# Evacuation of the last two PSUM regions, and the degree and degree-power chain that follows it

A Trainium2 kernel in raw Bass, reviewed for correctness before it was run.

## The reference

~~~python
import numpy as np
import jax
import jax.numpy as jnp
def _softmax(x, axis=-1):
    return jax.nn.softmax(x, axis=axis)
def _gelu(x):
    return jax.nn.gelu(x, approximate=True)
def _silu(x):
    return jax.nn.silu(x)
def _sigmoid(x):
    return jax.nn.sigmoid(x)
def _layernorm(x, axis=-1, eps=1e-05):
    m = jnp.mean(x, axis=axis, keepdims=True)
    v = jnp.var(x, axis=axis, keepdims=True)
    return (x - m) / jnp.sqrt(v + eps)
def _scatter_add(tgt, idx, src, axis=0):
    return tgt.at[idx].add(src)
def _segment_sum(src, seg, n):
    return jax.ops.segment_sum(src, seg, n)
kernel_name = 'mk_gnn_resnorm_d2_gnn_r8_ab39b9'
def setup_inputs(seed: int=0):
    np.random.seed(seed)
    _w = jnp.asarray
    def _rec_inputs():
        import jax
        import jax.numpy as jnp
        _gk = jax.random.key(seed)
        x = -0.0002928 + 1 * jax.random.normal(jax.random.fold_in(_gk, 1), (1024, 512), jnp.float32)
        src = jax.random.randint(jax.random.fold_in(_gk, 2), (16384,), 0, 1024, jnp.int32)
        dst = jax.random.randint(jax.random.fold_in(_gk, 3), (16384,), 0, 1024, jnp.int32)
        _o = jnp.argsort(dst, stable=True)
        src = src[_o]
        dst = dst[_o]
        edge_weight = jax.random.uniform(jax.random.fold_in(_gk, 12), (16384,), jnp.float32, 0.0, 0.999994)
        return (x, src, dst, edge_weight)
    x, src, dst, edge_weight = _rec_inputs()
    def _L0_gnn_setup():
        import jax, jax.numpy as jnp
        import numpy as np
        N_NODES = 1024
        D_MODEL = 512
        N_LAYERS = 2
        N_EDGES = 32768
        LEAKY_SLOPE = 0.01
        def _normalized_adj(edge_index, edge_weights, num_nodes):
            A = jnp.zeros((num_nodes, num_nodes), dtype=edge_weights.dtype)
            A = A.at[edge_index[0], edge_index[1]].add(edge_weights)
            deg = jnp.sum(A, axis=1)
            dinv = jnp.where(deg > 0, deg ** (-0.5), 0.0)
            return dinv[:, None] * A * dinv[None, :]
        key = jax.random.key(seed)
        ks = jax.random.split(key, 6)
        x = jax.random.normal(ks[0], (N_NODES, D_MODEL), dtype=jnp.float32)
        edge_weights = jax.random.uniform(ks[1], (N_EDGES,), dtype=jnp.float32)
        edge_index = jax.random.randint(ks[2], (2, N_EDGES), 0, N_NODES, dtype=jnp.int64)
        scale = 0.02
        W_gcn = jax.random.normal(ks[3], (N_LAYERS, D_MODEL, D_MODEL), dtype=jnp.float32) * scale
        b_gcn = jnp.zeros((N_LAYERS, D_MODEL), dtype=jnp.float32)
        W_mlp = jax.random.normal(ks[4], (N_LAYERS, D_MODEL, D_MODEL), dtype=jnp.float32) * scale
        b_mlp = jnp.zeros((N_LAYERS, D_MODEL), dtype=jnp.float32)
        return {'x': x, 'edge_weights': edge_weights, 'W_gcn': W_gcn, 'b_gcn': b_gcn, 'W_mlp': W_mlp, 'b_mlp': b_mlp, 'edge_index': edge_index}
    _L0_gnn_all = _L0_gnn_setup()
    _L0_gnn_in = {k: v for k, v in _L0_gnn_all.items() if k in ('W_gcn', 'b_gcn', 'W_mlp', 'b_mlp')}
    del _L0_gnn_all
    def _L1_gnn_setup():
        import jax, jax.numpy as jnp
        import numpy as np
        N_NODES = 6250
        def _gcn_conv(x, row, col, W, b, n_nodes):
            h = x @ W
            deg = jax.ops.segment_sum(jnp.ones(col.shape[0], x.dtype), col, num_segments=n_nodes)
            dis = jnp.where(deg > 0, jax.lax.rsqrt(deg), 0.0)
            norm = dis[row] * dis[col]
            msg = h[row] * norm[:, None]
            out = jax.ops.segment_sum(msg, col, num_segments=n_nodes)
            return out + b
        key = jax.random.key(seed)
        k1, k2, k3, k4 = jax.random.split(key, 4)
        N, E, FIN, FH = (N_NODES, 100000, 512, 512)
        x = jax.random.normal(k1, (N, FIN), dtype=jnp.float32)
        edge_index = jax.random.randint(k2, (2, E), 0, N, dtype=jnp.int64)
        W1 = jax.random.normal(k3, (FIN, FH), dtype=jnp.float32) * (1.0 / np.sqrt(FIN))
        b1 = jnp.zeros((FH,), jnp.float32)
        W2 = jax.random.normal(k4, (FH, FH), dtype=jnp.float32) * (1.0 / np.sqrt(FH))
        b2 = jnp.zeros((FH,), jnp.float32)
        return {'x': x, 'edge_index': edge_index, 'W1': W1, 'b1': b1, 'W2': W2, 'b2': b2}
    _L1_gnn_all = _L1_gnn_setup()
    _L1_gnn_in = {k: v for k, v in _L1_gnn_all.items() if k in ('W1', 'b1', 'W2', 'b2')}
    del _L1_gnn_all
    return {'x': x, 'src': src, 'dst': dst, 'edge_weight': edge_weight, 'L0_gnn_W_gcn': _L0_gnn_in['W_gcn'], 'L0_gnn_b_gcn': _L0_gnn_in['b_gcn'], 'L0_gnn_W_mlp': _L0_gnn_in['W_mlp'], 'L0_gnn_b_mlp': _L0_gnn_in['b_mlp'], 'L1_gnn_W1': _L1_gnn_in['W1'], 'L1_gnn_b1': _L1_gnn_in['b1'], 'L1_gnn_W2': _L1_gnn_in['W2'], 'L1_gnn_b2': _L1_gnn_in['b2']}
def reference(x, src, dst, edge_weight, L0_gnn_W_gcn, L0_gnn_b_gcn, L0_gnn_W_mlp, L0_gnn_b_mlp, L1_gnn_W1, L1_gnn_b1, L1_gnn_W2, L1_gnn_b2):
    import jax
    import jax.numpy as jnp
    def _L0_gnn_ref(x, edge_weights, W_gcn, b_gcn, W_mlp, b_mlp, edge_index):
        import jax, jax.numpy as jnp
        import numpy as np
        N_NODES = 1024
        D_MODEL = 512
        N_LAYERS = 2
        N_EDGES = 32768
        LEAKY_SLOPE = 0.01
        def _normalized_adj(edge_index, edge_weights, num_nodes):
            A = jnp.zeros((num_nodes, num_nodes), dtype=edge_weights.dtype)
            A = A.at[edge_index[0], edge_index[1]].add(edge_weights)
            deg = jnp.sum(A, axis=1)
            dinv = jnp.where(deg > 0, deg ** (-0.5), 0.0)
            return dinv[:, None] * A * dinv[None, :]
        N = x.shape[0]
        A_norm = _normalized_adj(edge_index, edge_weights, N)
        h = x
        for l in range(W_gcn.shape[0]):
            h = A_norm @ h
            h = h @ W_gcn[l] + b_gcn[l]
            h = jax.nn.leaky_relu(h @ W_mlp[l] + b_mlp[l], negative_slope=LEAKY_SLOPE)
        return h
    def _L1_gnn_ref(x, edge_index, W1, b1, W2, b2):
        import jax, jax.numpy as jnp
        import numpy as np
        N_NODES = 6250
        def _gcn_conv(x, row, col, W, b, n_nodes):
            h = x @ W
            deg = jax.ops.segment_sum(jnp.ones(col.shape[0], x.dtype), col, num_segments=n_nodes)
            dis = jnp.where(deg > 0, jax.lax.rsqrt(deg), 0.0)
            norm = dis[row] * dis[col]
            msg = h[row] * norm[:, None]
            out = jax.ops.segment_sum(msg, col, num_segments=n_nodes)
            return out + b
        n = x.shape[0]
        loops = jnp.arange(n, dtype=edge_index.dtype)
        row = jnp.concatenate([edge_index[0], loops])
        col = jnp.concatenate([edge_index[1], loops])
        h = _gcn_conv(x, row, col, W1, b1, n)
        h = jax.nn.relu(h)
        return _gcn_conv(h, row, col, W2, b2, n)
    edge_index = jnp.stack([src, dst])
    x = _layernorm(x + _L0_gnn_ref(x, edge_weight, L0_gnn_W_gcn, L0_gnn_b_gcn, L0_gnn_W_mlp, L0_gnn_b_mlp, edge_index), axis=-1)
    x = _layernorm(x + _L1_gnn_ref(x, edge_index, L1_gnn_W1, L1_gnn_b1, L1_gnn_W2, L1_gnn_b2), axis=-1)
    return x
_drawn_inputs = setup_inputs
def setup_inputs(seed=0):
    import zlib
    import numpy as np
    out = dict(_drawn_inputs(seed))
    spreads = {'L0_gnn_b_gcn': (0.0, 0.1),
     'L0_gnn_b_mlp': (0.0, 0.1),
     'L1_gnn_b1': (0.0, 0.1),
     'L1_gnn_b2': (0.0, 0.1)}
    factors = {'edge_weight': 8.0, 'L0_gnn_W_gcn': 4.571}
    for name, (base, spread) in spreads.items():
        noise = np.random.default_rng([zlib.crc32(name.encode()), seed]).standard_normal(out[name].shape)
        drawn = base * np.exp(spread * noise) if base else spread * noise
        out[name] = jnp.asarray(drawn.astype(out[name].dtype))
    for name, factor in factors.items():
        out[name] = (out[name] * factor).astype(out[name].dtype)
    return out
~~~

## The kernel before

This version passed the check below.

Parts that the change does not touch are left out, as marked.

~~~python
from contextlib import ExitStack
import concourse.bass as bass
from concourse import mybir
F32 = mybir.dt.float32
F32R = mybir.dt.float32r
BF16 = mybir.dt.bfloat16
I32 = mybir.dt.int32
U8 = mybir.dt.uint8
ALU = mybir.AluOpType
ACT = mybir.ActivationFunctionType
AX = mybir.AxisListType
P = 128
BANK = 512
SLOPE = 0.01
EPS = 1e-5
WINDOW = 12
REGION = 52
PITCH = 64
SLACK = 16
G = 16
R = 2
def gnn_resnorm(nc, x, src, dst, weight, wg, bg, wm, bm, w1, b1, w2, b2, out):
    N, D = x.shape
    E = src.shape[0]
    NB = N // P
    KD = D // P
    CH = E // P
    HALF = NB // 2
    COLS = NB * WINDOW
    NR = -(-(N - WINDOW + 1) // REGION)
    PER = E // N
    assert D == BANK and CH == P and N == 2 * BANK and NB == 8 and KD == 4 and CH * PER == N * PER * CH // N
    STEP = N // CH
# ... lines 34 to 37 left out
    AHEAD = 5
    LATE_END = NR - 1 - AHEAD
    BOUNDARIES = [(1, 4), (5, 8), (9, 12), (13, 14), (15, 16), (17, 17), (18, 19)]
# ... lines 41 to 46 left out
    NBATCH = len(BATCHES)
    SHARED = {5: {40: 16}, 7: {66: 8, 73: 8}}
    batch_of = {b: n for n, (b, _) in enumerate(BATCHES)}
    with ExitStack() as ctx:
        start = (nc.sbuf_base + 31) // 32 * 32
        KB = 1024
        ADJ, ATH, B1, B2, WA, WB, SM = (start + k * KB for k in (0, 64, 96, 128, 160, 176, 192))
        SIZES = {F32: 4, F32R: 4, I32: 4, BF16: 2}
# ... lines 55 to 110 left out
        again(B2, 16 * KB)
        late_ends = at("late_ends", B2, [P, 2, NB, NR - 1 - LATE_END, WINDOW], F32)
        again(B2)
        bias_rows = at("bias_rows", B2, [3, D], F32)
# ... lines 115 to 149 left out
        bias_bc = at("bias_bc", SM, [P, D], F32)
        deg_acc = at("deg_acc", SM, [P, NB, REGION], F32)
        LAST = len(BOUNDARIES) - 1
        SUMMED = BOUNDARIES[LAST - 1][1] + 1
        LATE = cursor[SM]
        ramp4 = at("ramp4", SM, [P, 4, P], BF16)
        tables = at("tables", SM, [P, 5, CH, R], BF16)
        src_i = at("src_i", SM, [P, P], I32)
        w_e = at("w_e", SM, [P, P], F32)
        dst_f = at("dst_f", SM, [P, P], F32)
        ramp = at("ramp", SM, [P, P], F32)
        dst_i = at("dst_i", SM, [P, P], I32)
        hi_i = at("hi_i", SM, [P, P], I32)
        lo_i = at("lo_i", SM, [P, P], I32)
        hi_f = at("hi_f", SM, [P, P], F32)
        lo_f = at("lo_f", SM, [P, P], F32)
        rel_f = at("rel_f", SM, [P, P], F32)
        col_f = at("col_f", SM, [P, P], F32)
        w_rest = at("w_rest", SM, [P, P], F32)
        assert cursor[SM] <= nc.sbuf_usable_end, (cursor[SM], nc.sbuf_usable_end)
        cursor[SM] = LATE
        tmp = at("tmp", SM, [P, 3, BANK], F32)
        col_scale = at("col_scale", SM, [P, N], F32)
        assert cursor[SM] <= nc.sbuf_usable_end
        cursor[SM] = LATE
        cnt_sums = at("cnt_sums", SM, [P, N], F32)
        used = [0]
        def columns(n):
            used[0] += n
            assert used[0] <= 200
            return small[:, used[0] - n:used[0]]
        deg, dinv, dis, power = columns(8), columns(8), columns(8), columns(8)
        deg_pos, deg_safe, deg1 = columns(8), columns(8), columns(8)
        deg_most, deg_last = columns(8), columns(8)
        bias_t, b1_t = columns(4), columns(4)
        stats, mean_var, rstd, shift = columns(12), columns(4), columns(4), columns(2)
        pidx, base_low, base_high, base = columns(1), columns(1), columns(1), columns(1)
        over_high, over_low, spill, off, off_sum = columns(1), columns(1), columns(1), columns(1), columns(1)
        ones_col = columns(1)
        bounds, jumps, jumped = columns(NR - 1), columns(NR - 1), columns(NR - 1)
        max_row = small[0:1, 199:200]
        psum = ctx.enter_context(nc.psum_tensor("psum", [P, 8, BANK], F32))
        flat_bytes = psum.rearrange("p b n -> p (b n)").bitcast(U8)
        WIDE = (4, 5, 6, 7)
        ring = []
        fillers = {3: [("wgt0", 0, 0, KD)], 10: [("wgt0", 1, 0, KD), ("wgt0", 2, 0, KD)], 15: [("wgt0", 3, 0, KD)],
                   27: [("wc0", 0, 0, KD)], 31: [("wc0", 1, 0, KD), ("prep", 4, 0, KD)], 34: [("wc0", 2, 0, 2)],
                   40: [("wc0", 2, 2, KD), ("wc0", 3, 0, 2)], 47: [("wc0", 3, 2, KD), ("bias0", 0, 0, KD)],
                   53: [("biasb0", 0, 0, KD), ("wgt1", 0, 0, KD), ("wgt1", 1, 0, KD)],
                   60: [("wgt1", 2, 0, KD), ("wgt1", 3, 0, KD)], 66: [("bias1", 0, 0, KD)],
                   73: [("biasb1", 0, 0, KD), ("wc1", 0, 0, 2)], 79: [("wc1", 0, 2, KD)], 86: [("wc1", 1, 0, 2)],
                   92: [("wc1", 1, 2, KD)], 99: [("wc1", 2, 0, 2)], 105: [("wc1", 2, 2, 3)], 112: [("wc1", 2, 3, KD)],
                   CH - 1: [("wc1", 3, 0, KD)]}
        stops = sorted(set(closing) | set(fillers))
        filling = [(name, i) for c in sorted(fillers) for name, i, k0, k1 in fillers[c] if k1 == KD]
        loads = {15: [16], 31: [32], 47: [48, 64], 73: [80], 86: [96], 105: [112]}
        ring += [("prep", 0, 5), ("prep", 1, 6), ("prep", 2, 7), ("prep", 3, 4)]
        n_fill = [0]
        def in_ring(name, i, banks):
            ring.append((name, i, banks[n_fill[0] % len(banks)]))
            n_fill[0] += 1
        for name, i in filling:
            in_ring(name, i, WIDE)
        for j in range(NB):
# ... lines 214 to 224 left out
        def bank(name, i=0):
            return psum[:, place[(name, i)], :]
        def sets_made(n):
            return sum(4 if m in SHARED else 5 for m in range(n + 1))
        def buffer_of(n):
            return max(0, n - 2) % 3
        def first_of(n):
            return BATCHES[n][0] if n < 3 else 0
        ends_of = [b + n - 1 for b, n in BATCHES]
        def batch_is_used(eng, n):
            if ends_of[n] in closing:
                eng.wait_ge(region_done, closing.index(ends_of[n]) + 1)
            else:
                eng.wait_ge(batch_used, sum(1 for c in ends_of[:n + 1] if c not in closing))
        def copies(r):
            return sum(4 if q % 2 else 2 for q in range(r + 1))
        def ends_at(kind, b0, b1):
            if b0 > LATE_END:
                return late_ends[:, kind, :, b0 - LATE_END - 1:b1 - LATE_END, :]
            return bass.AP(tensor=(cnt if kind else adj), offset=REGION * (b0 + AHEAD) + WINDOW,
                           ap=[[NB * N, P], [N, NB], [REGION, b1 + 1 - b0], [1, WINDOW]])
        sem = lambda name: ctx.enter_context(nc.semaphore(name))
        dst_in, src_in, w_in = sem("dst_in"), sem("src_in"), sem("w_in")
# ... lines 248 to 260 left out
        made, scaled, batch_used = sem("made"), sem("scaled"), sem("batch_used")
        region_done, head_added, evacuated = sem("region_done"), sem("head_added"), sem("evacuated")
        summed, deg_summed, deg_made = sem("summed"), sem("deg_summed"), sem("deg_made")
        adj_ready = sem("adj_ready")
        gen_ready, gen_done, gen_added, gen_step = sem("gen_ready"), sem("gen_done"), sem("gen_added"), sem("gen_step")
        gen_turned = sem("gen_turned")
        deg_ready, pow_ready, dinv_ready = sem("deg_ready"), sem("pow_ready"), sem("dinv_ready")
        wm_high_ready, wm_low_ready = sem("wm_high_ready"), sem("wm_low_ready")
        bg_high, bg_split = sem("bg_high"), sem("bg_split")
# ... lines 270 to 323 left out
        def _(pool):
# ... lines 325 to 328 left out
            pool.iota(base_high, [[0, 1]], base=SLACK, channel_multiplier=STEP, **loose).then_inc(consts, 1)
            pool.iota(bounds, [[REGION, NR - 1]], base=REGION, channel_multiplier=0, **loose).then_inc(consts, 1)
            pool.memset(jumps[:, 0::2], float(2 * BANK - REGION)).then_inc(consts, 1)
            pool.memset(jumps[:, 1::2], float(-2 * BANK - REGION)).then_inc(consts, 1)
            pool.iota(ramp4[:], [[0, 4], [1, P]], base=0, channel_multiplier=0, **loose).then_inc(consts, 1)
            pool.memset(none[:], 0.0).then_inc(consts, 1)
# ... lines 335 to 347 left out
            def sum_regions(n):
                pool.wait_ge(head_added, 2 * n + 1)
                region = lambda r: adj[:, :, REGION * r:REGION * (r + 1)]
                for r in range(BOUNDARIES[n - 1][1] + 1 if n else 1, BOUNDARIES[n][1] + 1):
                    if r > 1:
                        pool.wait_ge(summed, r - 1)
                    pool.tensor_tensor(deg_acc[:], region(0) if r == 1 else deg_acc[:], region(r), ALU.add)\
                        .then_inc(summed, 1)
            split_bg(0)
            sum_regions(0)
            split_bg(1)
            for n in range(1, LAST):
                sum_regions(n)
            pool.wait_ge(deg_ready, 1)
            to_power(deg_safe, dinv, NB)
            def add_loops(counts, read):
                diag = bass.AP(tensor=counts, offset=0, ap=[[NB * N, P], [N + P, NB], [1, P]])
                pool.tensor_tensor(diag, diag.bitcast(F32), ident[:].unsqueeze(1).broadcast_to([P, NB, P]),
                                   ALU.add).then_inc(diag_added, 1)
                pool.wait_ge(diag_added, 1)
                pool.tensor_tensor(cnt_sums[:], read[:, 0, :], read[:, 1, :], ALU.add).then_inc(sums_added, 1)
                for h in range(2, NB):
                    pool.wait_ge(sums_added, h - 1)
                    pool.tensor_tensor(cnt_sums[:], cnt_sums[:], read[:, h, :], ALU.add).then_inc(sums_added, 1)
            pool.wait_ge(adj_ready, 1)
            pool.wait_ge(evacuated, copies(NR - 1))
            pool.wait_ge(x_low_made, NB)
            uncovered = pool.value_load(flags[0:1, 0:1], min_val=0, max_val=1)
            with pool.If(uncovered > 0):
                add_loops(cnt_all, cnt_all[:])
            with pool.Else():
                add_loops(cnt, cnt[:].bitcast(F32))
            pool.wait_ge(taken["deg1"], 1)
            to_power(deg1, dis, NB)
# ... lines 382 to 388 left out
            for b in range(NB):
                pool.wait_ge(x1_low_made, NB)
                pool.tensor_tensor(xs[:, b, :], xs[:, b, :], bias_bc[:], ALU.add).then_inc(rested, 1)
            for b in range(NB):
                to_rstd(b, NB + b + 1)
        @block.scalar
        def _(act):
            def copy(dest, source, **kw):
                return act.activation(dest, source, ACT.Copy, **kw)
            act.wait_ge(prep_done, 1)
            copy(tables[:, 0], bank("prep", 0)[:, 0:P].unsqueeze(2).broadcast_to([P, P, R])).then_inc(low_ready, 1)
            act.wait_ge(prep_done, 2)
            copy(tables[:, 2], bank("prep", 1)[:, 0:P].unsqueeze(2).broadcast_to([P, P, R]))\
                .then_inc(first_term_ready, 1)
            act.wait_ge(prep_done, 4)
            copy(tables[:, 1], bank("prep", 3)[:, 0:P].unsqueeze(2).broadcast_to([P, P, R])).then_inc(column_ready, 1)
            act.wait_ge(rest_ready, 1)
            copy(tables[:, 3], w_rest[:].unsqueeze(2).broadcast_to([P, P, R])).then_inc(second_term_ready, 1)
            def split_wm(l, ks):
                act.wait_ge(wm_next_in if l else wm_in, 16)
                if l == 1:
                    act.wait_ge(done["bias0"], 1)
                for k in ks:
                    copy(wm_high[:, k, :], (wm_next if l else wm_raw)[:, k, :]).then_inc(wm_high_ready, 1)
            def evacuate(r):
                d0 = REGION * r
                slot = psum[:, 2 * (r % 2):2 * (r % 2) + 2, :].rearrange("p k (h d) -> p k h d", d=PITCH)
                act.wait_ge(region_done, r + 1)
                if r % 2 == 0:
                    d1 = min(d0 + PITCH, N)
                else:
                    d1 = min(d0 + REGION, N)
                for n, (b0, b1) in enumerate(BOUNDARIES):
                    if b0 + AHEAD == r:
                        act.wait_ge(head_added, 2 * (n + 1))
                lead = WINDOW if r % 2 else 0
                copy(adj[:, :, d0 + lead:d1], slot[:, 0, :, lead:d1 - d0]).then_inc(evacuated, 1)
                copy(cnt[:, :, d0 + lead:d1], slot[:, 1, :, lead:d1 - d0]).then_inc(evacuated, 1)
                if r % 2:
                    last = min(r + 1, NR - 1)
                    for kind in range(2):
                        ends = bass.AP(tensor=psum, offset=(2 * (r % 2) + kind) * BANK,
                                       ap=[[8 * BANK, P], [PITCH, NB], [REGION, last + 1 - r], [1, WINDOW]])
                        copy(ends_at(kind, r, last), ends).then_inc(evacuated, 1)
            def scale_columns(n, first, count):
                act.wait_ge(last_term_ready, 1)
                act.wait_ge(made, sets_made(n - 1) + 2)
                buf, own = buffer_of(n), first_of(n)
                for j in range(first, first + count):
                    copy(hot[buf][:, 3, own + j, :], hot[buf][:, 0, own + j, :],
                         scale=last_term[:, BATCHES[n][0] + j:BATCHES[n][0] + j + 1]).then_inc(scaled, 1)
            def upper_fill(name, i):
                act.wait_ge(done[name], i + 1)
                if name.startswith("biasb"):
                    if name == "biasb0":
                        copy(bias_t, bank(name)[:, 0:KD]).then_inc(taken[name], 1)
                    else:
                        copy(bias_bc[:], bank(name)).then_inc(taken[name], 1)
                elif name.startswith("bias"):
                    if name == "bias1":
                        act.wait_ge(done["biasb0"], 1)
                    copy(bias_rows[0:2, :], bank(name)[0:2, :]).then_inc(taken[name], 1)
                else:
                    dest = {"wgt0": wgt_high, "wgt1": wgt_high, "wc0": wca_high, "wc1": wcb_high}[name]
                    copy(dest[:, i, :], bank(name, i)).then_inc(high_made[name], 1)
            for c in stops:
                if c in closing:
                    evacuate(closing.index(c))
                for name, i, k0, k1 in fillers.get(c, []):
                    if k1 == KD and name != "prep":
                        upper_fill(name, i)
                for n, parts in SHARED.items():
                    if c in parts:
                        scale_columns(n, sum(v for k, v in parts.items() if k < c), parts[c])
                if c == 3:
                    split_wm(0, range(3))
                if c == closing[0]:
                    split_wm(0, range(3, KD))
                if c == 47:
                    split_wm(1, range(KD))
            def upper_at(name, h, j):
                act.wait_ge(done[name], j + 1)
                if name == "at" and j == 0:
                    act.wait_ge(done["wc1"], KD)
                copy(at_high[:, h * HALF:(h + 1) * HALF, j * P:(j + 1) * P],
                     bank(name, j).rearrange("p (b n) -> p b n", b=HALF)).then_inc(high_made[name], 1)
            def upper_x(j):
                if j == 0:
                    act.wait_ge(x_in, 16)
                    act.wait_ge(dinv_ready, 1)
                copy(x_high[:, j, :], x_raw[:, j, :], scale=dinv[:, j:j + 1]).then_inc(x_high_made, 1)
            upper_at("at", 0, 0)
            for j in range(NB):
                upper_x(j)
                if j + 1 < NB:
                    upper_at("at", 0, j + 1)
            for j in range(NB):
                upper_at("at_b", 1, j)
            for f in range(KD):
                act.wait_ge(done["g1_a"], f + 1)
                copy(g1_high[:, f, 0:BANK], bank("g1_a", f)).then_inc(high_made["g1_a"], 1)
            for f in range(KD):
                act.wait_ge(done["g1_b"], f + 1)
                copy(g1_high[:, f, BANK:], bank("g1_b", f)).then_inc(high_made["g1_b"], 1)
            def bias_row(n):
                act.wait_ge(taken["h1"], n + 1)
                act.activation(tmp[:, n % 3, :], tmp[:, n % 3, :], ACT.Identity,
                               bias=bias_t[:, n % KD:n % KD + 1]).then_inc(h1_biased, 1)
            def upper_row(n):
                h, f = divmod(n, KD)
                act.wait_ge(leaked, n + 1)
                copy(h1_high[:, f, h * BANK:(h + 1) * BANK], tmp[:, n % 3, :]).then_inc(row_high, 1)
            for n in range(2 * KD):
                bias_row(n)
# ... lines 503 to 505 left out
            for i in range(NB):
                act.wait_ge(done["y1"], i + 1)
                copy(y1_high[:, i, :], bank("y1", i), scale=dinv[:, i:i + 1]).then_inc(high_made["y1"], 1)
            for i in range(NB):
                act.wait_ge(shift_ready, i + 1)
                act.activation(xs[:, i, :], tmp[:, i % 3, :], ACT.Identity, bias=shift[:, i % 2:i % 2 + 1],
                               scale=rstd[:, 2 * (i % 2) + 1:2 * (i % 2) + 2]).then_inc(x1_ready, 1)
                act.wait_ge(x1_ready, i + 1)
                copy(x1_high[:, i, :], xs[:, i, :], scale=dis[:, i:i + 1]).then_inc(x1_high_made, 1)
            act.wait_ge(w1_in, 16)
            for k in range(KD):
                copy(w1_high[:, k, :], w1_raw[:, k, :]).then_inc(w1_high_made, 1)
            act.wait_ge(w2_in, 16)
            for k in range(KD):
                copy(w2_high[:, k, :], w2_raw[:, k, :]).then_inc(w2_high_made, 1)
            for n in range(2 * KD):
                h, f = divmod(n, KD)
                act.wait_ge(done["g2"], n + 1)
                copy(g2_high[:, f, h * BANK:(h + 1) * BANK], bank("g2", n)).then_inc(high_made["g2"], 1)
            act.wait_ge(b1_in, 16)
            for n in range(2 * KD):
# ... lines 527 to 530 left out
                act.wait_ge(h3_biased, n + 1)
                copy(h3_high[:, f, h * BANK:(h + 1) * BANK], row).then_inc(row_high, 1)
            for i in range(NB):
                act.wait_ge(done["y3"], i + 1)
                copy(y3_high[:, i, :], bank("y3", i), scale=dis[:, i:i + 1]).then_inc(high_made["y3"], 1)
        @block.tensor
        def _(pe):
            order = {(name, i): n for n, (name, i, _) in enumerate(ring)}
            def claim(name, i=0):
                b = place[(name, i)]
                for other, k, c in reversed(ring[:order[(name, i)]]):
                    if c == b:
                        if other == "prep":
                            if k in (0, 3):
                                pe.wait_ge(low_ready if k == 0 else column_ready, 1)
                            elif k == 1:
                                pe.wait_ge(weights_ready, 3)
                            else:
# ... lines 549 to 582 left out
            def load_offsets(c0):
                own = regs[c0 % (2 * G):c0 % (2 * G) + G]
                pe.load(own, off_row[0:1, c0:c0 + G])
                for j, r in enumerate(own):
                    offsets[c0 + j] = pe.snap(r, min_val=0, max_val=4 * (2 * BANK + REGION - 1),
                                              guaranteed_mod_val=0, out_of_modulus=4)
            def window(c, kind):
                return flat_bytes[:, bass.ds(offsets[c] + 4 * kind * BANK, 4 * BANK)].bitcast(F32)\
                    .rearrange("p (h d) -> p h d", d=PITCH)[:, :, 0:WINDOW]
            def clear(r):
                if r >= 2:
                    pe.wait_ge(evacuated, copies(r - 2))
                zeros = ramp4[:].rearrange("p q c -> p (q c)")
                for kind in range(2):
# ... lines 597 to 663 left out
            for c in range(CH):
# ... lines 665 to 672 left out
                if c in closing:
                    ins.then_inc(region_done, 1)
                elif c in ends_of:
                    ins.then_inc(batch_used, 1)
# ... lines 677 to 697 left out
            def turn_adjacency(name, h, j):
                if name == "at":
                    last = min(NR - 1, (P * (j + 1) - 1) // REGION)
                    pe.wait_ge(head_added, 2 * (1 + min(n for n, (_, b1) in enumerate(BOUNDARIES) if b1 >= last)))
                turn(claim(name, j), [adj[:, hb, j * P:(j + 1) * P] for hb in range(h * HALF, (h + 1) * HALF)])\
                    .then_inc(done[name], 1)
# ... lines 704 to 713 left out
            for j in range(3):
                turn_adjacency("at", 0, j)
            pe.wait_ge(evacuated, copies(NR - 1))
            for j in range(NB):
                pe.wait_ge(low_made["at"], j + 1)
# ... lines 719 to 814 left out
        def _(dve):
# ... lines 816 to 844 left out
            after(b)
            dve.tensor_tensor(off, off_sum, base, ALU.add).then_inc(edge_ready, 1)
            after(a)
            dve.wait_ge(edge_ready, 2)
            dve.scalar_tensor_tensor(out=col_f[:], in0=hi_f[:], scalar=float(WINDOW), in1=rel_f[:],
                                     op0=ALU.mult, op1=ALU.add).then_inc(edge_ready, 1)
            dve.wait_ge(prep_done, 3)
            dve.tensor_scalar(off_row[:], bank("prep", 2)[0:1, 0:P], 4.0, None, ALU.mult).then_inc(off_ready, 1)
# ... lines 853 to 873 left out
            def check_windows():
# ... lines 875 to 879 left out
                dve.scalar_tensor_tensor(out=spill, in0=over_low, scalar=-1.0, in1=over_high,
                                         op0=ALU.mult, op1=ALU.max).then_inc(spill_ready, 1)
            def take_flag():
                dve.wait_ge(prep_done, 5)
# ... lines 884 to 890 left out
                after(a)
                a = then(dve.tensor_tensor(step_row[:], step_row[:], bank("prep", 4)[0:1, 0:P], ALU.max))
                after(a)
                a = then(dve.tensor_reduce(max_row, step_row[:], AX.X, ALU.max))
                after(a)
                dve.tensor_scalar(flags[0:1, 0:1], max_row, 0.0, None, ALU.is_gt).then_inc(flag_ready, 1)
            dve.wait_ge(consts, 8)
            dve.wait_ge(low_ready, 1)
# ... lines 899 to 905 left out
            dve.wait_ge(second_term_ready, 1)
            dve.tensor_tensor(tables[:, 4], w_rest[:].unsqueeze(2).broadcast_to([P, P, R]), tables[:, 3],
                              ALU.subtract).then_inc(weights_ready, 3)
            make(0, 3)
            dve.tensor_tensor(last_term[:], w_rest[:], tables[:, 3, :, 0], ALU.subtract).then_inc(last_term_ready, 1)
            dve.wait_ge(weights_ready, 3)
            make(0, 4)
            def add_ends(n):
                b0, b1 = BOUNDARIES[n]
                dve.wait_ge(evacuated, copies(b1))
                for kind, sums in enumerate((adj, cnt)):
                    into = bass.AP(tensor=sums, offset=REGION * b0,
                                   ap=[[NB * N, P], [N, NB], [REGION, b1 + 1 - b0], [1, WINDOW]])
                    ends = ends_at(kind, b0, b1)
                    if kind:
                        dve.tensor_tensor(into, into.bitcast(F32), ends.bitcast(F32), ALU.add).then_inc(head_added, 1)
                    else:
                        dve.tensor_tensor(into, into, ends, ALU.add).then_inc(head_added, 1)
            def lower(name, i, dest, tile, high, scale=1.0):
                dve.wait_ge(high_made[name], i + 1)
# ... lines 926 to 955 left out
            make(5, 1)
            lower_fill("wc0", 1)
            for k in range(2, 5):
                make(5, k)
            take_flag()
            lower_fill("wc0", 2)
            add_ends(0)
            make_all(6)
            lower_fill("wc0", 3)
            make(7, 0)
            lower_wm(1)
            for i in range(2):
                lower_fill("wgt1", i)
            for k in range(1, 5):
                make(7, k)
            for i in range(2, KD):
                lower_fill("wgt1", i)
            add_ends(1)
            make_all(8)
            make(9, 0)
            make(9, 1)
            add_ends(2)
            for k in range(2, 5):
                make(9, k)
            lower_fill("wc1", 0)
            lower_fill("wc1", 1)
            uncovered = dve.value_load(flags[0:1, 0:1], min_val=0, max_val=1)
            add_ends(3)
            add_ends(4)
            lower_fill("wc1", 2)
            add_ends(5)
            dve.wait_ge(summed, SUMMED - 1)
            dve.tensor_reduce(deg_most, deg_acc[:], AX.X, ALU.add).then_inc(deg_summed, 1)
            add_ends(LAST)
            with dve.If(uncovered > 0):
                dve.wait_ge(deg_summed, 1)
                dve.wait_ge(evacuated, copies(NR - 1))
                dve.wait_ge(head_added, 2 * len(BOUNDARIES))
                dve.memset(adj[:], 0.0).then_inc(gen_added, 1)
                dve.memset(cnt_all[:], 0.0).then_inc(gen_added, 1)
                dve.tensor_copy(gen_src[:], src_i[:]).then_inc(gen_ready, 1)
                for q in range(BANK // P):
                    dve.tensor_scalar(gen_ramp[:, q * P:(q + 1) * P], ramp4[:, 0, :], float(q * P), None, ALU.add)\
                        .then_inc(gen_step, 1)
                dve.wait_ge(gen_turned, 1)
                dve.tensor_copy(gen_tab[:].rearrange("p a c -> p (a c)"), psum[:, 0, 0:3 * P]).then_inc(gen_step, 1)
                dve.wait_ge(gen_step, 5)
                dve.wait_ge(gen_added, 2)
                with dve.Fori(0, 2) as hf:
                    with dve.Fori(0, NB) as hb:
                        with dve.Fori(0, CH) as c:
                            n = (hf * NB + hb) * CH + c
                            col = bass.ds(c, 1)
                            dve.tensor_scalar(gen_sel[:], ramp4[:, 0, :], gen_tab[:, 1, col], None, ALU.is_equal)
                            dve.tensor_scalar(gen_hot[:, 0, :], gen_ramp[:], gen_tab[:, 0, col],
                                              gen_tab[:, 2, col], ALU.is_equal, ALU.mult)
                            dve.tensor_scalar(gen_hot[:, 1, :], gen_ramp[:], gen_tab[:, 0, col], None,
                                              ALU.is_equal).then_inc(gen_ready, 1)
                            dve.wait_ge(gen_done, n + 1)
                            for kind, sums in enumerate((adj, cnt_all)):
                                into = sums[:, bass.ds(hb, 1), bass.ds(hf * BANK, BANK)]\
                                    .rearrange("p a n -> p (a n)")
                                dve.tensor_tensor(into, into, psum[:, kind, :], ALU.add).then_inc(gen_added, 1)
                            dve.wait_ge(gen_added, 2 * n + 4)
                        dve.tensor_scalar(gen_tab[:, 1, :], gen_tab[:, 1, :], -float(P), None, ALU.add)\
                            .then_inc(gen_step, 1)
                        dve.wait_ge(gen_step, 6 + hf * (NB + 2) + hb)
                    dve.tensor_scalar(gen_tab[:, 1, :], gen_tab[:, 1, :], float(N), None, ALU.add)\
                        .then_inc(gen_step, 1)
                    dve.tensor_scalar(gen_tab[:, 0, :], gen_tab[:, 0, :], -float(BANK), None, ALU.add)\
                        .then_inc(gen_step, 1)
                    dve.wait_ge(gen_step, 5 + (hf + 1) * (NB + 2))
                dve.tensor_reduce(deg, adj[:], AX.X, ALU.add).then_inc(deg_made, 1)
            with dve.Else():
                dve.wait_ge(head_added, 2 * LAST + 1)
                dve.tensor_reduce(deg_last, adj[:, :, REGION * SUMMED:], AX.X, ALU.add).then_inc(deg_summed, 1)
                dve.wait_ge(deg_summed, 2)
                dve.tensor_tensor(deg, deg_most, deg_last, ALU.add).then_inc(deg_made, 1)
            dve.sem_inc(adj_ready, 1)
            def step(ins):
                steps["norm"] += 1
                ins.then_inc(norm, 1)
                dve.wait_ge(norm, steps["norm"])
            dve.wait_ge(deg_made, 1)
            step(dve.tensor_scalar(deg_pos, deg, 0.0, None, ALU.is_gt))
            dve.tensor_scalar(deg_safe, deg, 1.2e-38, None, ALU.max).then_inc(deg_ready, 1)
            def lower_at(name, h, j):
                s, c = slice(h * HALF, (h + 1) * HALF), slice(j * P, (j + 1) * P)
                lower(name, j, at_low[:, s, c], bank(name, j).rearrange("p (b n) -> p b n", b=HALF), at_high[:, s, c])
            def lower_x(j):
                dve.wait_ge(x_high_made, j + 1)
                dve.scalar_tensor_tensor(out=x_low[:, j, :], in0=x_raw[:, j, :], scalar=dinv[:, j:j + 1],
                                         in1=x_high[:, j, :].bitcast(F32), op0=ALU.mult, op1=ALU.subtract)\
                    .then_inc(x_low_made, 1)
            dve.wait_ge(pow_ready, 1)
            dve.tensor_tensor(dinv, dinv, deg_pos, ALU.mult).then_inc(dinv_ready, 1)
            lower_fill("wc1", 3)
            lower_at("at", 0, 0)
            for j in range(NB):
                lower_x(j)
                if j + 1 < NB:
                    lower_at("at", 0, j + 1)
            for j in range(NB):
                lower_at("at_b", 1, j)
            for f in range(KD):
                lower("g1_a", f, g1_low[:, f, 0:BANK], bank("g1_a", f), g1_high[:, f, 0:BANK])
            for h in range(2):
                dve.wait_ge(done["dinvb"], h + 1)
                if h == 0:
                    dve.wait_ge(region_done, NR)
                dve.tensor_copy(col_scale[:, h * BANK:(h + 1) * BANK], bank("dinvb", h)).then_inc(taken["dinvb"], 1)
            for f in range(KD):
                lower("g1_b", f, g1_low[:, f, BANK:], bank("g1_b", f), g1_high[:, f, BANK:])
            dve.wait_ge(done["deg1"], 1)
            dve.tensor_copy(deg1, bank("deg1")[:, 0:NB]).then_inc(taken["deg1"], 1)
            rows = [0, 0]
            def scale_row(name, n):
                r = rows[0]
                rows[0] += 1
                h = n // KD
                dve.wait_ge(done[name], n + 1)
                if r >= 3:
                    dve.wait_ge(row_low, r - 2)
                dve.tensor_tensor(tmp[:, r % 3, :], bank(name, n), col_scale[:, h * BANK:(h + 1) * BANK],
                                  ALU.mult).then_inc(taken[name], 1)
            def lower_row(dest, high, n):
# ... lines 1082 to 1089 left out
            def leak_row(n):
                row = tmp[:, n % 3, :]
                dve.wait_ge(h1_biased, n + 1)
                dve.scalar_tensor_tensor(out=row, in0=row, scalar=SLOPE, in1=row, op0=ALU.mult,
                                         op1=ALU.max).then_inc(leaked, 1)
            for n in range(2 * KD):
                scale_row("h1", n)
# ... lines 1097 to 1106 left out
            def moments(b, z):
                st, mv = stats[:, 6 * (b % 2):6 * (b % 2) + 6], mean_var[:, 2 * (b % 2):2 * (b % 2) + 2]
                step(dve.bn_stats(st, z))
                step(dve.bn_aggr(mv, st))
                dve.tensor_scalar(rstd[:, 2 * (b % 2):2 * (b % 2) + 1], mv[:, 1:2], EPS, None, ALU.add)\
                    .then_inc(var_ready, 1)
            def normalize(b, z, count):
# ... lines 1114 to 1131 left out
            for b in range(NB):
# ... lines 1133 to 1137 left out
                dve.scalar_tensor_tensor(out=z_of(b), in0=bank("h2", b), scalar=dinv[:, b:b + 1], in1=bias_bc[:],
                                         op0=ALU.mult, op1=ALU.add).then_inc(taken["h2"], 1)
                if b:
                    shift_of(b - 1)
                dve.wait_ge(taken["h2"], b + 1)
                step(dve.scalar_tensor_tensor(out=z_of(b), in0=z_of(b), scalar=SLOPE, in1=z_of(b), op0=ALU.mult,
                                              op1=ALU.max))
                step(dve.tensor_tensor(z_of(b), z_of(b), xs[:, b, :], ALU.add))
                moments(b, z_of(b))
# ... lines 1147 to 1168 left out
            for b in range(NB):
# ... lines 1170 to 1173 left out
                dve.scalar_tensor_tensor(out=z_of(b), in0=bank("h4", b), scalar=dis[:, b:b + 1], in1=xs[:, b, :],
                                         op0=ALU.mult, op1=ALU.add).then_inc(taken["h4"], 1)
                dve.wait_ge(taken["h4"], b + 1)
                moments(b, z_of(b))
                normalize(b, z_of(b), NB + b + 1).then_inc(out_ready, 1)
INPUTS = ["x", "src", "dst", "edge_weight", "L0_gnn_W_gcn", "L0_gnn_b_gcn", "L0_gnn_W_mlp", "L0_gnn_b_mlp",
          "L1_gnn_W1", "L1_gnn_b1", "L1_gnn_W2", "L1_gnn_b2"]
def kernel(**inputs):
# ... lines 1182 to 1186 left out
    for name in INPUTS:
        a = np.ascontiguousarray(inputs[name])
        arrays[f"in_{name}"] = a
        args.append(nc.dram_tensor(f"in_{name}", a.shape, mybir.dt.from_np(a.dtype), kind="ExternalInput").ap())
    out = nc.dram_tensor("out", inputs["x"].shape, F32, kind="ExternalOutput").ap()
# ... lines 1192 to 1195 left out
~~~

## The change

The change shortens the path from the last edge window to the power that normalises the adjacency. ScalarE holds regions 18 and 19 back and evacuates them together, adjacency first and counts second, so that VectorE can sum degrees before the counts are out. The degree becomes a sum of three partial sums: the regions GpSimd has already accumulated, the last stretch of `adj`, and the overlap columns still in `late_ends`. The last boundary addition then moves behind the request for the power.

~~~diff
--- before.py
+++ after.py
@@ -179,9 +179,9 @@
             assert used[0] <= 200
             return small[:, used[0] - n:used[0]]
         deg, dinv, dis, power = columns(8), columns(8), columns(8), columns(8)
         deg_pos, deg_safe, deg1 = columns(8), columns(8), columns(8)
-        deg_most, deg_last = columns(8), columns(8)
+        deg_parts = columns(8 * 3).rearrange("p (h a) -> p h a", a=3)
         bias_t, b1_t = columns(4), columns(4)
         stats, mean_var, rstd, shift = columns(12), columns(4), columns(4), columns(2)
         pidx, base_low, base_high, base = columns(1), columns(1), columns(1), columns(1)
         over_high, over_low, spill, off, off_sum = columns(1), columns(1), columns(1), columns(1), columns(1)
@@ -429,8 +429,17 @@
                     for kind in range(2):
                         ends = bass.AP(tensor=psum, offset=(2 * (r % 2) + kind) * BANK,
                                        ap=[[8 * BANK, P], [PITCH, NB], [REGION, last + 1 - r], [1, WINDOW]])
                         copy(ends_at(kind, r, last), ends).then_inc(evacuated, 1)
+            def evacuate_last():
+                d18, d19 = REGION * (NR - 2), REGION * (NR - 1)
+                for kind, sums in enumerate((adj, cnt)):
+                    slots = [psum[:, 2 * (r % 2) + kind, :].rearrange("p (h d) -> p h d", d=PITCH) for r in range(2)]
+                    act.wait_ge(region_done, NR - 1)
+                    copy(sums[:, :, d18:d18 + PITCH], slots[0]).then_inc(evacuated, 1)
+                    act.wait_ge(region_done, NR)
+                    copy(sums[:, :, d19 + WINDOW:], slots[1][:, :, WINDOW:N - d19]).then_inc(evacuated, 1)
+                    copy(ends_at(kind, NR - 1, NR - 1), slots[1][:, :, 0:WINDOW].unsqueeze(2)).then_inc(evacuated, 1)
             def scale_columns(n, first, count):
                 act.wait_ge(last_term_ready, 1)
                 act.wait_ge(made, sets_made(n - 1) + 2)
                 buf, own = buffer_of(n), first_of(n)
@@ -451,9 +460,11 @@
                 else:
                     dest = {"wgt0": wgt_high, "wgt1": wgt_high, "wc0": wca_high, "wc1": wcb_high}[name]
                     copy(dest[:, i, :], bank(name, i)).then_inc(high_made[name], 1)
             for c in stops:
-                if c in closing:
+                if c == closing[NR - 1]:
+                    evacuate_last()
+                elif c in closing and c != closing[NR - 2]:
                     evacuate(closing.index(c))
                 for name, i, k0, k1 in fillers.get(c, []):
                     if k1 == KD and name != "prep":
                         upper_fill(name, i)
@@ -982,14 +993,26 @@
             uncovered = dve.value_load(flags[0:1, 0:1], min_val=0, max_val=1)
             add_ends(3)
             add_ends(4)
             lower_fill("wc1", 2)
-            add_ends(5)
+            add_ends(LAST - 1)
             dve.wait_ge(summed, SUMMED - 1)
-            dve.tensor_reduce(deg_most, deg_acc[:], AX.X, ALU.add).then_inc(deg_summed, 1)
-            add_ends(LAST)
+            dve.tensor_reduce(deg_parts[:, :, 0:1], deg_acc[:], AX.X, ALU.add).then_inc(deg_summed, 1)
+            dve.wait_ge(evacuated, copies(NR - 3) + 2)
+            dve.tensor_reduce(deg_parts[:, :, 1:2], adj[:, :, REGION * SUMMED:], AX.X, ALU.add).then_inc(deg_summed, 1)
+            dve.wait_ge(evacuated, copies(NR - 3) + 3)
+            dve.tensor_reduce(deg_parts[:, :, 2:3], ends_at(0, *BOUNDARIES[LAST]), AX.XY, ALU.add)\
+                .then_inc(deg_summed, 1)
+            dve.wait_ge(deg_summed, 3)
+            dve.tensor_reduce(deg, deg_parts[:], AX.X, ALU.add).then_inc(deg_made, 1)
+            def degrees():
+                dve.wait_ge(deg_made, 1)
+                dve.tensor_scalar(deg_safe, deg, 1.2e-38, None, ALU.max).then_inc(deg_ready, 1)
+                dve.tensor_scalar(deg_pos, deg, 0.0, None, ALU.is_gt).then_inc(deg_made, 1)
             with dve.If(uncovered > 0):
-                dve.wait_ge(deg_summed, 1)
+                add_ends(LAST)
+                dve.wait_ge(deg_made, 1)
+                dve.wait_ge(summed, SUMMED - 1)
                 dve.wait_ge(evacuated, copies(NR - 1))
                 dve.wait_ge(head_added, 2 * len(BOUNDARIES))
                 dve.memset(adj[:], 0.0).then_inc(gen_added, 1)
                 dve.memset(cnt_all[:], 0.0).then_inc(gen_added, 1)
@@ -1024,22 +1047,19 @@
                         .then_inc(gen_step, 1)
                     dve.tensor_scalar(gen_tab[:, 0, :], gen_tab[:, 0, :], -float(BANK), None, ALU.add)\
                         .then_inc(gen_step, 1)
                     dve.wait_ge(gen_step, 5 + (hf + 1) * (NB + 2))
-                dve.tensor_reduce(deg, adj[:], AX.X, ALU.add).then_inc(deg_made, 1)
+                dve.tensor_reduce(deg, adj[:], AX.X, ALU.add).then_inc(gen_step, 1)
+                dve.wait_ge(gen_step, 5 + 2 * (NB + 2) + 1)
+                degrees()
             with dve.Else():
-                dve.wait_ge(head_added, 2 * LAST + 1)
-                dve.tensor_reduce(deg_last, adj[:, :, REGION * SUMMED:], AX.X, ALU.add).then_inc(deg_summed, 1)
-                dve.wait_ge(deg_summed, 2)
-                dve.tensor_tensor(deg, deg_most, deg_last, ALU.add).then_inc(deg_made, 1)
+                degrees()
+                add_ends(LAST)
             dve.sem_inc(adj_ready, 1)
             def step(ins):
                 steps["norm"] += 1
                 ins.then_inc(norm, 1)
                 dve.wait_ge(norm, steps["norm"])
-            dve.wait_ge(deg_made, 1)
-            step(dve.tensor_scalar(deg_pos, deg, 0.0, None, ALU.is_gt))
-            dve.tensor_scalar(deg_safe, deg, 1.2e-38, None, ALU.max).then_inc(deg_ready, 1)
             def lower_at(name, h, j):
                 s, c = slice(h * HALF, (h + 1) * HALF), slice(j * P, (j + 1) * P)
                 lower(name, j, at_low[:, s, c], bank(name, j).rearrange("p (b n) -> p b n", b=HALF), at_high[:, s, c])
             def lower_x(j):
@@ -1047,8 +1067,9 @@
                 dve.scalar_tensor_tensor(out=x_low[:, j, :], in0=x_raw[:, j, :], scalar=dinv[:, j:j + 1],
                                          in1=x_high[:, j, :].bitcast(F32), op0=ALU.mult, op1=ALU.subtract)\
                     .then_inc(x_low_made, 1)
             dve.wait_ge(pow_ready, 1)
+            dve.wait_ge(deg_made, 2)
             dve.tensor_tensor(dinv, dinv, deg_pos, ALU.mult).then_inc(dinv_ready, 1)
             lower_fill("wc1", 3)
             lower_at("at", 0, 0)
             for j in range(NB):
~~~

## The check

The check is the build for the chip, then a run in the instruction-level simulator with its race detector on. The run must end, and the outputs must be finite and agree with the reference within bounds. The ways it can end:

A. it passes
B. a data race: two accesses to the same memory (SBUF, PSUM or DRAM) that nothing orders, a PSUM bank conflict among them
C. a semaphore race: a wait that different increments can meet, or an increment or clear that is not ordered with a wait and can change what the wait sees
D. deadlock or hang: instructions wait on each other for ever, whether the build finds the cycle, the simulator stops, or the run times out
E. NaN or inf turns up in an output or on the way
F. wrong values: finite, but they differ from the reference by more than the check allows
G. a read of memory that was never written or still holds another tile's data, or an access out of bounds
H. the build refuses the kernel: no space, an operand or instruction that the hardware rules do not allow, or a check of the builder such as low-precision accumulation
I. the chip stops the program with an error

## The review, before the run

Constants: N = 1024, REGION = 52, WINDOW = 12, so NR = 20, LATE_END = 14, LAST = 6 and SUMMED = 18. Region 18 starts at column 936 and region 19 at 988.

**Counts on `evacuated`.** `copies(17)` is 54. `evacuate_last` adds three increments per kind: 55 and 56 for the `adj` columns of regions 18 and 19, 57 for the `adj` ends, 58 to 60 for `cnt`. The total is 60 = `copies(NR - 1)`. VectorE's waits at `copies(NR - 3) + 2` = 56 and `+ 3` = 57 match what it then reads. PE's visible waits need at most 54 inside the edge loop and 60 after it, so deferring region 18 blocks nobody. Safe.

**Shapes.** `slots[1][:, :, WINDOW:N - d19]` is 24 columns, as is `sums[:, :, 1000:]`. The ends copy is [P, 8, 1, 12] on both sides. `ends_at(0, 18, 19)` takes `late_ends` entries 3 and 4. `columns` reaches about 177 of 200, clear of `max_row` at 199. Safe.

**Degree sum.** Regions 0 to 17 come from `deg_acc` after `summed` ≥ 17. Columns 936 to 1023 and the ends of boundaries 18 and 19 complete the row. `wait_ge(deg_summed, 3)` precedes the final reduce, and `wait_ge(deg_made, 2)` covers `deg_pos`. `add_ends(LAST)` writes `adj` only after the reduces that read it have completed. Safe.

**PSUM.** Regions 18 and 19 use banks 0–1 and 2–3, and each read waits on `region_done`. The fillers use banks 4–7. Safe.

**`adj` and `cnt` as scratch for ends: the least trusted place.** For `b0 <= LATE_END`, `ends_at` parks overlap columns inside `adj` and `cnt` at `REGION * (b0 + AHEAD) + WINDOW`. Boundary group 3 is (13, 14). `evacuate(13)` therefore parks its ends at columns 948–959 and 1000–1011, and `add_ends(3)` on VectorE reads them from there.

The old `evacuate(18)` protected these columns: `if b0 + AHEAD == r: act.wait_ge(head_added, 2 * (n + 1))` gives 13 + 5 = 18, so ScalarE waited for `head_added` ≥ 8. Region 19 followed in ScalarE order.

The loop now skips `closing[NR - 2]`, and `evacuate_last` waits only on `region_done`. Its first copy writes columns 936–999, over 948–959. Its second writes 1000–1023, over 1000–1011. Both happen for `adj` and for `cnt`.

Another path could order the two:
- `region_done` comes from PE, which depends on VectorE's `make` calls. The last are `make(9, 2..4)`, and these stand before `add_ends(3)` in VectorE's program.
- The late fillers `wc1` 2 and 3 reuse banks last held by `bias1` and `biasb1`, which ScalarE frees. `wc1` 0 and 1 follow `wgt1` 2 and 3, lowered before `add_ends(1)`.
- The latest remaining `head_added` wait on ScalarE is at region 14, for 6, which covers groups 0 to 2 only.
- `clear(19)` waits for `evacuated` 54, which ScalarE reaches without `add_ends(3)`.
- GpSimd's `sum_regions(3)` follows `add_ends(3)`, but neither ScalarE nor PE waits on it before these copies.

No visible chain runs from the reads in `add_ends(3)` to ScalarE's overwrite. In typical timing VectorE probably reads first, so the values may well come out right. A detector that follows semaphores should still report the unordered read and write.

**Remaining doubts.** The [P, 8, 1] outputs and the `AX.XY` reduce should be accepted by the builder. The `If` branch was re-counted: `gen_step` ends at 5 + 20 + 1, and its `deg` write follows `deg_made`.

Chances: A 0.11, B 0.79, C 0.02, D 0.02, E 0.01, F 0.02, G 0.01, H 0.02, I 0.00.

Forecast: B.

## The result

The version failed with a data race.

~~~text
RaceCondition: Single-core race (core 0)
WRITE(adj_49) without proper synchronization with prior op READ(adj_49) which is DVE instruction #106, but this WRITE is only synchronized with DVE instructions through #103.
Prior Instruction I-4128 : DVE TensorTensor wait:S[evacuated]>=44 out=[dt.float32@adj_49_set+676:[[8192, 128], [1024, 8], [52, 2], [1, 12]]] in=[dt.float32@adj_49_set+676:[[8192, 128], [1024, 8], [52, 2], [1, 12]], dt.float32@adj_49_set+948:[[8192, 128], [1024, 8], [52, 2], [1, 12]]] op=AluOpType.add  update:S[head_added]++1
Current Instruction I-513 : ACT Activation wait:S[region_done]>=19 out=[dt.float32@adj_49_set+936:[[8192, 128], [1024, 8], [1, 64]]] in=[dt.float32@psum_set:[[4096, 128], [1, 512]], 0, 1, 0] func=ActivationFunctionType.Copy  update:S[evacuated]++1
~~~

## The repair

A later version passed the same check. Against the failing version:

~~~diff
--- before.py
+++ after.py
@@ -426,18 +426,21 @@
                 copy(cnt[:, :, d0 + lead:d1], slot[:, 1, :, lead:d1 - d0]).then_inc(evacuated, 1)
                 if r % 2:
                     last = min(r + 1, NR - 1)
                     for kind in range(2):
                         ends = bass.AP(tensor=psum, offset=(2 * (r % 2) + kind) * BANK,
                                        ap=[[8 * BANK, P], [PITCH, NB], [REGION, last + 1 - r], [1, WINDOW]])
                         copy(ends_at(kind, r, last), ends).then_inc(evacuated, 1)
             def evacuate_last():
                 d18, d19 = REGION * (NR - 2), REGION * (NR - 1)
+                for n, (b0, b1) in enumerate(BOUNDARIES):
+                    if NR - 2 <= b0 + AHEAD < NR:
+                        act.wait_ge(head_added, 2 * (n + 1))
                 for kind, sums in enumerate((adj, cnt)):
                     slots = [psum[:, 2 * (r % 2) + kind, :].rearrange("p (h d) -> p h d", d=PITCH) for r in range(2)]
                     act.wait_ge(region_done, NR - 1)
                     copy(sums[:, :, d18:d18 + PITCH], slots[0]).then_inc(evacuated, 1)
                     act.wait_ge(region_done, NR)
                     copy(sums[:, :, d19 + WINDOW:], slots[1][:, :, WINDOW:N - d19]).then_inc(evacuated, 1)
                     copy(ends_at(kind, NR - 1, NR - 1), slots[1][:, :, 0:WINDOW].unsqueeze(2)).then_inc(evacuated, 1)
             def scale_columns(n, first, count):
                 act.wait_ge(last_term_ready, 1)
~~~

## Why

`ends_at` keeps overlap columns in parts of `adj` and `cnt` that are not yet filled. For `b0 <= LATE_END` its offset is `REGION * (b0 + AHEAD) + WINDOW`. Group 3 of `BOUNDARIES` is (13, 14), so its ends lie at columns 52·18 + 12 = 948 to 959, and 52 further on at 1000 to 1011. `evacuate(13)` writes them, and `add_ends(3)` on VectorE reads them.

Those columns belong to regions 18 and 19. In the version before, `evacuate(18)` protected them with `if b0 + AHEAD == r: act.wait_ge(head_added, 2 * (n + 1))`. Here 13 + 5 = 18 and n = 3, so ScalarE waited for 8. `evacuate(19)` came later on the same engine.

The change takes region 18 out of the general path with `elif c in closing and c != closing[NR - 2]:` and handles region 19 in `evacuate_last()`. That function waits only on `region_done`. The `head_added` wait for group 3 disappeared with the call.

The message carries this arithmetic. The prior DVE instruction writes `adj` at +676 = 52·13 and reads +948 with step 52, count 2. Its wait is 44, and `copies(14)` is 8·2 + 7·4 = 44. It is therefore the `adj` half of `add_ends(3)`.

The ACT instruction waits for `region_done` ≥ 19 = `NR - 1` and writes 64 columns from +936 = 52·18. It is the first copy in `evacuate_last`. Columns 936 to 999 contain 948 to 959.

The detector found ACT ordered after DVE instruction #103 only, while the read is #106. `region_done` orders ACT behind PE, and PE behind the `make` calls on VectorE, the last of which stand before `add_ends(3)`. It would fit if #103 were the last `make`, with the two `lower_fill("wc1", …)` steps between. Parts of those helpers and of PE's edge loop are left out, so that path and that numbering are not settled.

By the code, three more overwrites had the same gap: `adj` 1000 to 1023 over 1000 to 1011, and both stretches of `cnt`. The message names only the first.

The repair adds one loop before the copies. Its test `NR - 2 <= b0 + AHEAD < NR` means 18 ≤ b0 + 5 < 20, which among the groups only b0 = 13 meets. ScalarE then waits for `head_added` ≥ 8.

Each `add_ends` call increments `head_added` twice, on one engine and in the order 0 to 3. The value 8 therefore means that both reads of group 3 are complete. All the later copies on ScalarE follow that wait, so the one wait covers all four overwrites. Groups 4 to 6 need none, because their ends lie in `late_ends`.

This cures the fault: the read is now really ordered before the overwrite, and the repaired version passed. The wait closed no cycle, since the repaired version ran to its end. The wait inside `add_ends(3)` is `evacuated` ≥ 44, which ScalarE reaches at region 14, before `evacuate_last`.

The three added lines are the whole repair. The three-part degree sum, `degrees()`, the moved `add_ends(LAST)` and the new `evacuated` counts stayed as they were in the passing version, so they are not the cause.

The evidence does not settle whether any output value would have been wrong.

## On a chip

It could do harm: if VectorE fell behind, `add_ends(3)` would add columns of regions 18 and 19 in place of the parked ends, giving wrong `adj` and `cnt` with no error. The Trainium skill, "Trainium Architecture — The Big Picture", says that engines run in parallel and that unsynchronised access to the same memory is a real hazard; the overlap itself rests on the code. Whether the timing on a chip would ever let ScalarE arrive first is not shown.

## The review in hindsight

The review forecast B and named the very pair in the message: the read of 948–959 by `add_ends(3)`, and the first copy of `evacuate_last` over 936–999.

The deciding step was to compute where `ends_at` parks group 3 and then ask what had guarded those columns. It found `if b0 + AHEAD == r: act.wait_ge(head_added, 2 * (n + 1))`, worked out 13 + 5 = 18, and saw that the loop no longer calls `evacuate` for that region.

It then looked for another path, through `region_done`, the fillers, `clear(19)` and the remaining `head_added` wait of 6 at region 14, and found none that reached past the `make` calls. The detector's ordering, which stops short of the read, agrees.

It kept apart the likely timing, in which VectorE reads first, from what the semaphores guarantee, and so chose B over F. It also listed the unreported overwrites in `cnt` and at 1000–1011. The evidence shows no real flaw.

## What to carry to other kernels

When a special case replaces a call to a general helper, list every wait inside that helper and show where each one now lives, including waits that only fire for certain indices. Where a buffer's unfilled part serves as scratch, compute the scratch columns in numbers and check that each later write over them waits for the scratch's last reader. A wait on the producer of the new data, such as `region_done` here, does not by itself order the write behind the reader of the old data.
